# A change to a kernel

A Trainium2 kernel in Tile. Each change is traced through the code before it is run; then its result is given, and at the end why.

## The inputs

From the reference program:

~~~python
kernel_name = 'mk_gnn_preln_d1_gnn_r16_0e191d'
~~~

The reference program's inputs, by name, type and shape:

~~~text
x: float32 [3125, 768]
src: int32 [53125]
dst: int32 [53125]
L0_gnn_W1: float32 [768, 1024]
L0_gnn_a_src1: float32 [4, 256]
L0_gnn_a_dst1: float32 [4, 256]
L0_gnn_b1: float32 [1024]
L0_gnn_g1: float32 [1024]
L0_gnn_be1: float32 [1024]
L0_gnn_Wr1: float32 [768, 1024]
L0_gnn_br1: float32 [1024]
L0_gnn_W2: float32 [1024, 768]
L0_gnn_a_src2: float32 [1, 768]
L0_gnn_a_dst2: float32 [1, 768]
L0_gnn_b2: float32 [768]
L0_gnn_g2: float32 [768]
L0_gnn_be2: float32 [768]
L0_gnn_Wr2: float32 [1024, 768]
L0_gnn_br2: float32 [768]
~~~

## The kernel

This version passes the check below. Parts that the changes do not touch are left out, as marked.

~~~python
from contextlib import ExitStack
from itertools import count
import concourse.bass as bass
import concourse.tile as tile
from concourse import mybir
from concourse.bass import ds
from concourse.masks import make_identity
from concourse._compat import with_exitstack
F32 = mybir.dt.float32
F32R = mybir.dt.float32r
BF16 = mybir.dt.bfloat16
F8 = mybir.dt.float8e4
I32 = mybir.dt.int32
I16 = mybir.dt.int16
AF = mybir.ActivationFunctionType
OP = mybir.AluOpType
AX = mybir.AxisListType
PSUM = bass.MemoryType.PSUM
DRAM = bass.MemoryType.DRAM
DVE = mybir.EngineType.DVE
# ... lines 21 to 26 left out
J = 17
S = J * 128
QUARTERS = [(0,), (0,), (0,), (0,), (0, 1), (1,), (1,), (1,), (1, 2), (2,), (2,), (2,), (2, 3), (3,), (3,), (3,), (3,)]
# ... lines 30 to 33 left out
FROM = [0, 5, 9, 13]
POS = [FROM[j % 4] + j // 4 for j in range(J)]
# ... lines 36 to 61 left out
):
    nc = tc.nc
    N, D = x.shape
    E = src.shape[0]
    H, C1 = a_src1.shape
    HC = H * C1
    C2 = W2.shape[1]
    P = 128
    NB = -(-N // P)
    LAST = N - (NB - 1) * P
    Q = 125
    F = E // Q
    NK1, NK2 = D // 128, HC // 128
    R2 = C2 + 2
# ... lines 76 to 82 stand in the diff
    NG = n_late // 2
    late_in = [late[2 * i:2 * i + 2] for i in range(NG)]
    late_in[-1] += late[2 * NG:]
    WIDE = 2 * P + LAST
    assert late[-1] == NB - 1 and n_late % 2 == 1
    JL = 4 * -(-LAST // 32)
    NQ = 4 * NB
    W = WIN + 64
    EV = -(-E // 32)
    assert F * Q == E and NQ <= 128 and N < CODE - 2 and (NB + 1) * P * CODE < 1 << 24
    def rows_of(b):
        return P if b < NB - 1 else LAST
    def cols_of(i):
        return sum(rows_of(b) for b in late_in[i])
    def tiles_of(b):
        return J if b < NB - 1 else JL
# ... lines 99 to 105 stand in the diff
    h1T_d = dram.tile([NB, 128, NK2, P], F32, name="h1T_d")
    alo1_d = dram.tile([128 * J, 2 * H * NB], F32, name="alo1_d")
    pk_d = dram.tile([EV * 32 + W], I32, name="pk_d")
    views_d = dram.tile([EV, W], I32, name="views_d")
    rel16_d = dram.tile([NB * S], I16, name="rel16_d")
    src16_d = dram.tile([NB * S], I16, name="src16_d")
    slo16_d = dram.tile([NB * S], I16, name="slo16_d")
    keep_d = dram.tile([H * NB, S + 2], BF16, name="keep_d")
    hot_d = dram.tile([NB, 128, WIN], F8, name="hot_d")
    parts_d = dram.tile([2, C2], F32, name="parts_d")
# ... lines 116 to 123 left out
    iota_i = const.tile([128, 128], I32, name="iota_i")
# ... lines 125 to 127 left out
    node_i = const.tile([128, 1], I32, name="node_i")
# ... lines 129 to 134 left out
    idx_s = const.tile([128, NB * J], I32, name="idx_s")
# ... lines 136 to 144 left out
    asad1 = const.tile([P, NB, 2 * H], F32, name="asad1")
# ... lines 146 to 150 left out
        return bass.AP(tensor=vec.tensor, offset=vec.offset, ap=[[0, parts], [1, n]])
# ... lines 152 to 158 left out
    def store_rows(q, dst_, b, t):
        for o, e in pieces(b):
            q.dma_start(dst_[b * P + o:b * P + e, :], t[o:e])
# ... lines 162 to 165 left out
    def split_biases(pool):
# ... lines 167 to 171 left out
        hi = pool.tile([128, C2 // 128], F32R, name="ball_hi")
        nc.vector.tensor_copy(hi, v)
        lo = pool.tile([128, C2 // 128], F32R, name="ball_lo")
        nc.vector.tensor_sub(lo, v, hi.bitcast(F32))
        for i, t in enumerate((hi, lo)):
# ... lines 177 to 181 left out
    def divided(pool, v, shape, name, by=P):
        t = pool.tile(shape, F32, name=name + "t")
        nc.vector.tensor_scalar(t, v, 1.0 / by, -0.5 + 0.5 / by, op0=OP.mult, op1=OP.add)
        ti = pool.tile(shape, I32, name=name + "i")
# ... lines 186 to 190 left out
        nc.vector.tensor_scalar(up, t, float(by), None, op0=OP.is_ge)
# ... lines 192 to 196 left out
    def edge_list(ep, pe):
        d_i = ep.tile([Q, F + 1], I32, name="d_i")
        nc.sync.dma_start(d_i[:, :F], dst.rearrange("(p f) -> p f", f=F))
        nc.sync.dma_start(d_i[:Q - 1, F:], dst.rearrange("(p f) -> p f", f=F)[1:, 0:1])
# ... lines 201 to 207 stand in the diff
        nc.vector.memset(pad, NB * P * CODE)
        nc.sync.dma_start(pk_d[E:], pad)
        yield
        d_f = ep.tile([Q, F + 1], F32, name="d_f")
        nc.vector.tensor_copy(d_f, d_i)
        s_f = ep.tile([Q, F], F32, name="s_f")
# ... lines 214 to 225 stand in the diff
        yield
        cnt = ep.tile([Q, NQ + 3], F32, name="cnt")
        first = ep.tile([Q, 1], I32, name="first")
        nc.vector.tensor_scalar(first, d_i[:, 0:1], 5, None, op0=OP.logical_shift_right)
        mark = ep.tile([Q, 6], F32, name="marks")
        for i in range(3):
            nc.vector.tensor_scalar(mark[:, i:i + 1], first, float(i + 1), None, op0=OP.add)
# ... lines 233 to 239 stand in the diff
        nc.vector.tensor_scalar(cnt[:, :NT], iota_f[:Q, :NT], mark[:, 2:3], float(F), op0=OP.is_ge, op1=OP.mult)
        part = ep.tile([Q, NT], F32, name="part")
        for i in range(2):
            nc.vector.tensor_scalar(part, iota_f[:Q, :NT], mark[:, i:i + 1], below[:, i:i + 1],
                                    op0=OP.is_equal, op1=OP.mult)
# ... lines 245 to 251 stand in the diff
        nc.vector.scalar_tensor_tensor(cnt[:, NT + 1:], below[:, 0:1], 2.0, cnt[:, NT + 1:], op0=OP.mult, op1=OP.add)
        ones = ep.tile([Q, 1], F32, name="ones")
        nc.vector.memset(ones, 1.0)
# ... lines 255 to 286 left out
        nc.vector.tensor_reduce(flag_f, bad, axis=AX.X, op=OP.max)
        nc.vector.tensor_copy(flag, flag_f)
        at = ep.tile([1, NQ], I32, name="at")
        nc.vector.tensor_scalar(at, over, 0.0, float(E - 1), op0=OP.max, op1=OP.min)
        low = ep.tile([1, NQ], I32, name="low")
        nc.vector.tensor_scalar(low, at, 31, None, op0=OP.bitwise_and)
        two = ep.tile([1, 2, NQ], F32, name="two")
        nc.vector.tensor_copy(two[:, 1], low)
        nc.vector.tensor_scalar(at, at, 5, None, op0=OP.logical_shift_right)
# ... lines 296 to 302 left out
    def windows(pe):
        with tc.tile_pool(name="cw", bufs=1, side="right", reuse_waits="tile") as ep:
            n = NQ
            w = ep.tile([n, W], I32, name="w_in")
            nc.gpsimd.indirect_dma_start(
                out=w, out_offset=None, in_=views_d[:, :],
                in_offset=bass.IndirectOffsetOnAxis(ap=view[:n, 0:1], axis=0))
# ... lines 310 to 314 left out
            q_i = ep.tile([128, 1], I32, name="q_i")
# ... lines 316 to 320 left out
            nc.vector.scalar_tensor_tensor(back[:n], back[:n], 32.0 * CODE, ahead_s[:n], op0=OP.mult, op1=OP.subtract)
            tails = ep.tile([n, P], I32, name="tails")
            nc.vector.memset(tails, 0)
            yield
            a = ep.tile([n, W], I32, name="w_a")
            m = ep.tile([n, W], I32, name="w_m")
            nc.vector.tensor_scalar(a, w, base[:n], None, op0=OP.subtract)
# ... lines 328 to 333 left out
            t = ep.tile([n, W + 32], I32, name="w_t")
            nc.vector.memset(t[:, W:], 0)
            yield
            s = 1
            while s <= 32:
                nc.vector.tensor_scalar(m, w, s * CODE, None, op0=OP.bitwise_and)
# ... lines 340 to 346 stand in the diff
            nc.vector.tensor_scalar(a[:, :WIN], v, 0.0, back[:n], op0=OP.is_gt, op1=OP.mult)
            nc.vector.tensor_add(v, v, a[:, :WIN])
            nc.sync.dma_start(tails[1:], w[:n - 1, 512:WIN])
# ... lines 350 to 353 left out
            nc.vector.tensor_scalar(m[:, :WIN], m[:, :WIN], 1.0, 0.0, op0=OP.subtract, op1=OP.max)
# ... lines 355 to 358 left out
            nc.vector.tensor_scalar(r16[:, 0], m[:, :WIN], 1.0, None, op0=OP.subtract)
# ... lines 360 to 363 left out
        with tc.tile_pool(name="wn", bufs=1, side="right", reuse_waits="tile") as ep:
# ... lines 365 to 368 left out
            for _ in range(4):
                yield
            for t, to in ((k16, rel_s), (s16, idx_s)):
# ... lines 372 to 374 left out
                pt = pe.tile([128, 512], F32, name="pe")
# ... lines 376 to 379 left out
                nc.vector.tensor_copy(to.rearrange("p (b j) -> p j b", j=J),
                                      pt[:, :J * NB].rearrange("p (j b) -> p j b", b=NB))
            hi_i = ep.tile([128, NB * J], I32, name="hi_i")
            nc.vector.tensor_scalar(hi_i, idx_s, P.bit_length() - 1, None, op0=OP.logical_shift_right)
            for o, e, j in CLASSES:
                nc.vector.tensor_copy(hi_s.rearrange("p (b j) -> p b j", j=J)[:, :, o:e],
                                      hi_i.rearrange("p (b j) -> p b j", j=J)[:, :, j::4])
# ... lines 387 to 392 left out
    def last_slots(pool, upto):
        nc.vector.tensor_scalar(upto, upto, -1.0, 0.0, op0=OP.add, op1=OP.max)
        nc.vector.tensor_scalar(upto, upto, float(S - 1), None, op0=OP.min)
        yield
        j, p = divided(pool, upto, [128, NB], "ul", 128)
        yield
        nc.vector.scalar_tensor_tensor(p, p, float(J), j, op0=OP.mult, op1=OP.add)
        q, r = divided(pool, j, [128, NB], "um", 4)
        yield
        nc.vector.scalar_tensor_tensor(p, q, -3.0, p, op0=OP.mult, op1=OP.add)
        nc.vector.scalar_tensor_tensor(q, r, 3.0, p, op0=OP.mult, op1=OP.add)
        nc.vector.tensor_scalar(r, r, 1.0, None, op0=OP.min)
# ... lines 405 to 420 stand in the diff
    def norm_steps(pool, z, n, apart=1):
        f = n // 2
        P = z.shape[0]
# ... lines 424 to 428 left out
        for _ in range(apart):
# ... lines 430 to 432 left out
        for _ in range(apart // 2 + 1):
# ... lines 434 to 451 left out
    def one_hot(pool, list_, n, name, bufs=3):
# ... lines 453 to 459 left out
    def own_products(heads, pp, oh, tabd_b, bufs=1):
        n = 6 * heads
        pd = pp.tile([128, 512], F32, name="pd", bufs=bufs)[:, :J * n]
        for c in range(WIN // 128):
            o = FROM[c % 4] + c // 4
            nc.tensor.matmul(pd[:, o * n:(o + 4) * n], oh[:, c * 128:(c + 1) * 128],
                             tabd_b.rearrange("p q t v -> p (q t v)"), start=(c == 0), stop=True,
                             skip_group_check=True)
# ... lines 468 to 486 left out
    def rows_and_slots(heads, pp, tag, bufs):
        R, G = heads * NB, group_of(heads)
# ... lines 489 to 507 left out
    def weights(heads, own, al, alo, keep, sr, xs, pp, nq, fill, steps):
        R = heads * NB
# ... lines 510 to 527 left out
        for _ in to_rows(al, xs):
# ... lines 529 to 537 left out
        for _ in to_slots(bw, lambda js, p: nc.vector.tensor_max(m[:, js], p, a_s[:, js])):
# ... lines 539 to 548 left out
        for i, _ in enumerate(to_rows(al, xs)):
# ... lines 550 to 553 left out
        for i, _ in enumerate(to_slots(xs, lambda js, p: nc.scalar.activation(alo[:, js, heads:, :], p, AF.Copy))):
# ... lines 555 to 557 left out
    def sums(heads, cols, table, al, alo_d, ahead, lag, gp, ap, pp, end, more, pace, first=None, delay=0.0):
# ... lines 559 to 591 left out
        def ask(b):
            ao = asked[b] = ap.tile([128, 2 * heads, NB], F32, name="ao", bufs=3)
            nc.gpsimd.indirect_dma_start(
                out=ao.rearrange("p v b -> p (v b)"), out_offset=None, in_=alo_d[:, :],
                in_offset=bass.IndirectOffsetOnAxis(ap=at_last[:, b:b + 1], axis=0))
        turns = count()
        owns = {}
        def fetch(b, k):
            got = {}
            for j in ROUNDS[k]:
# ... lines 602 to 604 left out
                nc.gpsimd.indirect_dma_start(
                    out=g, out_offset=None, in_=table[:, :],
                    in_offset=bass.IndirectOffsetOnAxis(ap=idx_s[:, b * J + j:b * J + j + 1], axis=0))
# ... lines 608 to 617 left out
        def weights_of(b, j):
            c = b * J + j
            lo, hi = 32 * QUARTERS[j][0], 32 * QUARTERS[j][-1] + 32
# ... lines 621 to 626 left out
        with tc.manual_schedule(engines={PE, ACT, DVE}):
            ready = fetch(0, 0)
            for b in range(NB):
                pa = pp.tile([P, 2, 512], F32, name="pa", bufs=2)
                opened = set()
                last_q = (rows_of(b) - 1) // 32
                for k, js in enumerate(ROUNDS):
# ... lines 634 to 638 left out
                    for o in range(0, width, n):
                        for q, w, g in made:
                            to = (o // f, q)
                            nc.tensor.matmul(pa[32 * q:32 * q + 32, o // f, o % f:o % f + n], w[:, o // cols, :],
                                             g[:, o:o + n], start=to not in opened, stop=False,
                                             skip_group_check=True)
                            opened.add(to)
# ... lines 646 to 650 left out
                running.append(finish(b, owns.pop(b), pa))
            k = 0
            while running:
# ... lines 654 to 660 stand in the diff
        g1_c = mp.tile([128, NK2], F32, name="g1_c")
        be1_c = mp.tile([128, NK2], F32, name="be1_c")
        keep1 = mp.tile([H * NB, S + 2], BF16, name="keep1")
        with tc.tile_pool(name="h0", bufs=1) as hp, tc.tile_pool(name="pm1", bufs=1, space=PSUM) as pm1, \
                ExitStack() as right, tc.manual_schedule(engines={PE}):
            w1 = mp.tile([128, NK1, W1C], F32, tag="W", name="w1")
            ring = mp.tile([128, NK1 * HC // D, D], F32, tag="B", name="ring")
            AHEAD = NK1 * HC // D
            h0, groups, later_in = {}, [], {}
            so = right.enter_context(tc.tile_pool(name="so1", bufs=1, side="right"))
# ... lines 671 to 678 stand in the diff
                def fetch(b):
                    load_rows(nc.sync, ring[:, b % AHEAD], x, b)
                found = {}
                def stats(b):
                    P = rows_of(b)
# ... lines 684 to 692 left out
                def normal(b):
                    P = rows_of(b)
                    xt = ring[:P, b % AHEAD]
                    mv, sd = found.pop(b)
                    rstd = dp.tile([P, 1], F32, name="bn_rs", bufs=4)
                    nc.vector.reciprocal(rstd, sd)
                    nc.vector.tensor_scalar(xt, xt, mv[:, 0:1], rstd, op0=OP.subtract, op1=OP.mult)
                def flip(b):
                    r = rows_of(b)
                    if b in late:
# ... lines 703 to 709 stand in the diff
                        if i % GB == 0:
                            groups.append(hp.tile([128, NK1, GB * P], F32, name=f"h0g{i // GB}"))
                        h0[b] = groups[-1][:, :, i % GB * P:i % GB * P + P]
                    xt = ring[:r, b % AHEAD]
                    for k0 in range(0, NK1, 3):
                        pt = pp.tile([128, 4, 128], F32, name="pt", bufs=3)
                        for k in range(3):
                            nc.tensor.transpose(pt[:, k, :r], xt[:, (k0 + k) * 128:(k0 + k + 1) * 128],
                                                ident[:r, :r])
                        nc.scalar.activation(h0[b][:, k0:k0 + 3, :], pt[:, :3, :r], AF.Relu)
                    if b + AHEAD < NB:
                        fetch(b + AHEAD)
                    for i in range(NG):
# ... lines 723 to 771 stand in the diff
                        for i, a in enumerate((a_src2, a_dst2)):
                            nc.sync.dma_start(ab2[:, i, :], bcast(a, C2, 128))
                        w2k = {}
                        def get(k):
                            if k < NK2:
                                w2k[k] = fp.tile([128, C2], F32, name="w2k")
                                nc.sync.dma_start(w2k[k], W2[k * 128:(k + 1) * 128, :])
                        get(0)
                        get(1)
                        yield
                        for k in range(NK2):
# ... lines 783 to 786 left out
                            get(k + 2)
                            if k % 2:
                                yield
                def own_lookups():
                    with tc.tile_pool(name="sd1", bufs=1, side="right", reuse_waits="tile") as sb:
# ... lines 792 to 795 left out
                        def table(b0, b1):
                            n = b1 - b0
                            part = parts_of(sb, asad1[:, b0:b1].rearrange("p b v -> p (b v)"), n * 2 * H, "own%d" % b0)
                            t = sb.tile([P, n, 4, 3, 2 * H], BF16, name="tabd%d" % b0)
                            v = lambda i: part[:, i, :].rearrange("p (b v) -> p b v", v=2 * H)
                            by_quarter(t, v, n, H)
                            for i in range(3):
# ... lines 803 to 809 stand in the diff
                                ohs[b] = one_hot(sb, ds_.pop(b), WIN, "ohd")
                                if b + 3 < NB:
                                    ds_[b + 3] = window(sb, b + 3)
                                hot = sb.tile([128, WIN], F8, name="hot", bufs=3)
# ... lines 814 to 825 stand in the diff
                listed = False
                def beside():
                    nonlocal listed
                    with tc.tile_pool(name="fa", bufs=1, side="right", reuse_waits="tile") as ap:
                        abs1 = folded(ap, H, C1, a_src1, a_dst1, nc.sync)
                        yield
                        yield from fold(abs1, w1, NK1, H, C1, w1[:, :, HC:])
                    with tc.tile_pool(name="el", bufs=1, side="right", reuse_waits="tile") as ep:
                        yield from edge_list(ep, pp)
                    yield from windows(pp)
                    listed = True
                    yield from fold_w2()
# ... lines 838 to 844 stand in the diff
                for b in range(-1 - LEAD, NB):
                    if b == -1 - LEAD:
                        nc.vector.memset(w1[:, :, 0:HC:C], 0.0)
# ... lines 848 to 853 stand in the diff
                    if b > 3 and b + LEAD + 1 < NB:
                        stats(b + LEAD + 1)
                    if 0 <= b + LEAD < NB:
                        normal(b + LEAD)
                    if b >= 0:
# ... lines 859 to 871 stand in the diff
                while not listed:
                    some(wide_, 1)
                    some(work, 1)
                wr1 = mp.tile([128, NK1, HC], F32, tag="B", name="wr1")
                for k in range(NK1):
                    nc.sync.dma_start(wr1[:, k, :], Wr1[k * 128:(k + 1) * 128, :])
                def early():
                    for gi in range(EARLY):
                        for m in range(NK2):
                            if m % 2 == 0:
                                rt = hp.tile([128, GB, 2, P], F32, name="rt", bufs=2)
                            pm = pm1.tile([128, 512], F32, name="pm", bufs=3)
                            for k in range(NK1):
                                nc.tensor.matmul(pm, wr1[:, k, m * 128:(m + 1) * 128], groups[gi][:, k, :],
                                                 start=(k == 0), stop=(k == NK1 - 1))
                                if k == NK1 - 1:
                                    nc.scalar.activation(rt[:, :, m % 2, :], pm.rearrange("p (b n) -> p b n", n=P),
# ... lines 889 to 892 left out
                                yield
                fill = early()
                split_biases(mp)
# ... lines 896 to 907 stand in the diff
            with tc.tile_pool(name="pq1", bufs=1, space=PSUM) as pp, tc.manual_schedule(engines={ACT, DVE}):
                with tc.tile_pool(name="sb1", bufs=1) as sb:
                    n = J * H * NB
                    pick = scr[:, :n].rearrange("p (j h b) -> p j h b", h=H, b=NB)
                    def ends_of_lists():
                        of_i = sb.tile([128, 128], I32, name="of_i")
# ... lines 914 to 919 left out
                        same = sb.tile([128, 128], F32, name="same")
# ... lines 921 to 927 left out
                        held_p = pp.tile([128, 512], F32, name="pq", bufs=4)
                        nc.tensor.matmul(held_p[:NB, :4], cnt, mine_f, start=True, stop=True)
                        held = sb.tile([NB, 4], F32, name="held")
                        nc.vector.tensor_copy(held, held_p[:NB, :4])
                        yield
                        begin = sb.tile([NB, 4], F32, name="begin")
                        nc.vector.memset(begin, 0.0)
                        for q in range(3):
                            nc.vector.tensor_add(begin[:, q + 1:q + 2], begin[:, q:q + 1], held[:, q:q + 1])
                            nc.vector.tensor_scalar(begin[:, q + 1:q + 2], begin[:, q + 1:q + 2], 512.0 * (q + 1), None,
                                                    op0=OP.max)
                        yield
                        begin_p = pp.tile([128, 512], F32, name="pq", bufs=4)
                        nc.tensor.transpose(begin_p[:4, :NB], begin, ident[:NB, :NB])
# ... lines 942 to 947 left out
                        upto_p = pp.tile([128, 512], F32, name="pq", bufs=4)
                        nc.tensor.matmul(upto_p[:, :NB], tri, cnt, start=True, stop=False)
                        nc.tensor.matmul(upto_p[:, :NB], spot, turned, start=False, stop=True)
                        upto = sb.tile([128, NB], F32, name="upto")
                        nc.vector.tensor_copy(upto, upto_p[:, :NB])
                        yield
                        yield from last_slots(sb, upto)
                    nc.sync.dma_start(keep1, keep_d)
# ... lines 956 to 963 stand in the diff
                        ohh = sb.tile([128, J, NB], BF16, name="ohh", bufs=3)
                        nc.vector.tensor_tensor(
                            ohh, iota_f[:, None, :NB].to_broadcast([128, J, NB]),
# ... lines 967 to 974 stand in the diff
                    weights(H, own, al1, alo1, keep1, sr, xs1, pp, 4, fill, (8, 20, 6))
                for _ in fill:
                    pass
        with tc.tile_pool(name="w2", bufs=1, reuse_waits="tile") as wp, tc.tile_pool(name="e1", bufs=2, reuse_waits="tile") as ep, \
                tc.tile_pool(name="a1", bufs=1, reuse_waits="tile") as ap, \
                tc.tile_pool(name="g1", bufs=1, reuse_waits="tile") as gp, tc.tile_pool(name="pg1", bufs=1, space=PSUM) as pp:
            loaded, made, whole, gone = {}, {}, set(), set()
            def load(i, k, q=nc.sync):
                if i < NG:
                    n = cols_of(i)
                    t = loaded[i, k] = wp.tile([128, WIDE], F32, name="h0k", bufs=11)
                    q.dma_start(t[:, :n], h0T_d[i][:, k, :n])
            for k in range(NK1):
                load(0, k, nc.scalar)
            b1_b = wp.tile([P, HC], F32, name="b1_b")
            nc.sync.dma_start(b1_b, bcast(b1, HC))
            def later():
                for i, members in enumerate(late_in):
                    n = cols_of(i)
                    held = [b for g in late_in[:i] for b in g]
                    while len([b for b in held if b not in gone]) + len(members) > 4:
# ... lines 996 to 998 left out
                    for m in range(NK2):
                        pm = pp.tile([128, 512], F32, name="pr", bufs=2)
# ... lines 1001 to 1016 left out
            def first():
# ... lines 1018 to 1026 left out
            def end1(b, z, share):
# ... lines 1028 to 1035 left out
                for h in range(H):
                    cs = slice(h * C1, (h + 1) * C1)
# ... lines 1038 to 1044 left out
                def flip(k0):
                    pt = pp.tile([128, 512], F32, name="p2", bufs=2).rearrange("p (k n) -> p k n", n=128)
# ... lines 1047 to 1061 left out
                row = ep.tile([P, RW], F32, name="row2")[:r]
# ... lines 1063 to 1078 left out
    with tc.tile_pool(name="m2", bufs=1, reuse_waits="tile") as mp, \
            tc.tile_pool(name="pg2", bufs=1, space=PSUM, reuse_waits="tile") as pp:
# ... lines 1081 to 1084 left out
        def small(shape, name, dt=F32, bufs=1):
            return mp.tile(shape, dt, name=name, bufs=bufs)
# ... lines 1087 to 1090 left out
        slots = [small([128, J, 32], f"slots{i}") for i in range(2)]
# ... lines 1092 to 1141 left out
        def residuals():
            for i, b in enumerate(makes):
# ... lines 1144 to 1158 left out
                for c, pm in enumerate(pms):
                    cs = slice(c * f, (c + 1) * f)
                    nc.vector.tensor_add(xr[:r, cs], pm[:, :f], xr[:r, cs])
                whole.add(b)
        fill = residuals()
# ... lines 1164 to 1168 left out
        line = [(p, k, j) for p, b in enumerate(order) for k, js in enumerate(ROUNDS) for j in js if j < tiles_of(b)]
        asked = freed = 0
        def fetch():
            nonlocal asked
            while asked < min(len(line), freed + RING):
                p, _, j = line[asked]
# ... lines 1175 to 1177 left out
                nc.gpsimd.indirect_dma_start(
                    out=g, out_offset=None, in_=table2[:, :],
                    in_offset=bass.IndirectOffsetOnAxis(ap=idx_s[:, c:c + 1], axis=0))
# ... lines 1181 to 1198 left out
        def softmax(p):
            nonlocal w0, v0, top0
            b = order[p]
            at, e = slots[p % 2], pens.pop(p)
# ... lines 1203 to 1252 left out
        def finish(p):
# ... lines 1254 to 1257 left out
            for i in range(2):
                cs = slice(i * f, (i + 1) * f)
# ... lines 1260 to 1335 left out
):
    nc = tc.nc
    N, D = x.shape
    E = src.shape[0]
    H, C1 = a_src1.shape
    HC = H * C1
    C2 = W2.shape[1]
    P = 125
    NB = N // P
    NT = E // P
# ... lines 1346 to 1350 left out
    NK1, NK2 = D // 128, HC // 128
    NI = NB * KB
    assert NI % P == 0
    NIK = NI // P
    const = ctx.enter_context(tc.tile_pool(name="const", bufs=1))
    state = ctx.enter_context(tc.tile_pool(name="state", bufs=1))
    dram = ctx.enter_context(tc.tile_pool(name="dram", bufs=1, space=DRAM))
    table1 = dram.tile([N, R1], F32, name="table1")
# ... lines 1359 to 1381 left out
        return bass.AP(tensor=vec.tensor, offset=vec.offset, ap=[[0, parts], [1, n]])
    def rows(t, b):
        return t[b * P:(b + 1) * P, :]
    def edges_prologue():
        with tc.tile_pool(name="ep", bufs=1) as ep, tc.tile_pool(name="epp", bufs=1, space=PSUM) as epp:
            mnmx = ep.tile([CR, 2, TB], F32, name="mnmx")
            for name, v, all_ in (("d", dst, dst_all), ("s", src, src_all)):
# ... lines 1389 to 1392 left out
                pt = epp.tile([P, NT], F32, name="pt" + name)
# ... lines 1394 to 1420 left out
            t2 = ep.tile([NB, NT], F32, name="t2")
# ... lines 1422 to 1425 left out
            lo = ep.tile([NB, 2], F32, name="lo")
# ... lines 1427 to 1459 left out
            first = ep.tile([P, 1, NB], F32, name="first")
# ... lines 1461 to 1472 left out
    def fold(pool, tmp, tags, w, nk, heads, cols, a_s, a_d, name):
        wa = pool.tile([128, nk, 2 * heads], F32, name=name)
        for m, a in ((0, a_s), (1, a_d)):
            ab = tmp.tile([128, heads * cols], F32, name=name + "b", tag=tags[0])
# ... lines 1477 to 1506 left out
        row = acc[:, b * R1:b * R1 + R]
# ... lines 1508 to 1534 left out
    def attend(heads, cols, R, table):
# ... lines 1536 to 1542 left out
        with tc.tile_pool(name="gp", bufs=1) as gp, tc.tile_pool(name="lw", bufs=2) as lw, \
                tc.tile_pool(name="lp", bufs=1, space=PSUM) as lp:
# ... lines 1545 to 1637 left out
    with tc.tile_pool(name="w1", bufs=1) as wp, tc.tile_pool(name="d1", bufs=2) as dp:
        w1 = wp.tile([128, NK1, HC], F32, name="w1")
# ... lines 1640 to 1643 left out
        with tc.tile_pool(name="wr1", bufs=1) as wrp, tc.tile_pool(name="pd1", bufs=1, space=PSUM) as pp:
# ... lines 1645 to 1662 left out
    with tc.tile_pool(name="wr2", bufs=1) as wp, tc.tile_pool(name="d2", bufs=2) as dp, \
            tc.tile_pool(name="pd2", bufs=1, space=PSUM) as pp:
# ... lines 1665 to 1693 left out
    with tc.tile_pool(name="v3", bufs=1) as wp, tc.tile_pool(name="d3", bufs=3) as dp:
# ... lines 1695 to 1739 left out
~~~

## The check

Each version is built for the chip and then run in the instruction-level simulator with its race detector on. The run must end, and the outputs must be finite and agree with the reference within bounds. A version can fail by a data race, a semaphore race, a deadlock, NaN or inf, wrong values, a read of memory that it has not written, or a refusal by the build. The simulator fills memory that was never written with NaN and refuses most reads of bytes that still belong to an earlier tile. Tile gives a tile its slot at its first write; tiles of one tag take their slots in the order in which the code first writes them, while other ready work may be reordered; a deadlock over slots is found when the kernel is built.

## Change 1, to the kernel above

~~~diff
--- before.py
+++ after.py
@@ -76,7 +76,6 @@
     RW = C2 + 16
     GB = 4
     EARLY = 3
-    ASKED = 12
     n_late = NB - EARLY * GB
     late = [b for b in range(NB) if (b + 1) * n_late // NB > b * n_late // NB]
     soon = [b for b in range(NB) if b not in late]
@@ -99,7 +98,6 @@
     const = ctx.enter_context(tc.tile_pool(name="const", bufs=1))
     dram = ctx.enter_context(tc.tile_pool(name="dram", bufs=1, space=DRAM))
     table1 = dram.tile([N, HC], F32, name="table1")
-    as_d = dram.tile([NB * P, H], F32, name="as_d")
     table2 = dram.tile([N, RW], F32, name="table2")
     h0T_d = dram.tile([NG, 128, NK1, WIDE], F32, name="h0T_d")
     r1T_d = dram.tile([NB, 128, NK2, P], F32, name="r1T_d")
@@ -201,7 +199,7 @@
         end = ep.tile([1, 1], I32, name="end")
         nc.vector.memset(end, -1)
         nc.sync.dma_start(d_i[Q - 1:, F:], end)
-        s_i = ep.tile([Q, F], I32, name="s_i")
+        s_i = ep.tile([Q, F], I32, tag="s_i", name="s_i")
         nc.sync.dma_start(s_i, src.rearrange("(p f) -> p f", f=F))
         tail = EV * 32 + W - E
         pad = ep.tile([1, tail], I32, name="pad")
@@ -214,12 +212,12 @@
         nc.vector.tensor_copy(s_f, s_i)
         own = ep.tile([Q, F], F32, name="own")
         nc.vector.tensor_tensor(own, d_f[:, :F], s_f, OP.is_equal)
-        end_ = ep.tile([Q, F], F32, name="end_")
+        end_ = ep.tile([Q, F], F32, tag="end_", name="end_")
         nc.vector.tensor_tensor(end_, d_f[:, :F], d_f[:, 1:], OP.not_equal)
         nc.vector.tensor_tensor(own, own, end_, OP.mult)
         nc.vector.tensor_scalar(s_f, s_f, 1.0, None, op0=OP.add)
         nc.vector.scalar_tensor_tensor(s_f, own, float(CODE - 1), s_f, op0=OP.mult, op1=OP.max)
-        pk = ep.tile([Q, F], I32, name="pk")
+        pk = ep.tile([Q, F], I32, tag="s_i", name="pk")
         nc.vector.scalar_tensor_tensor(pk, d_f[:, :F], float(CODE), s_f, op0=OP.mult, op1=OP.add)
         nc.sync.dma_start(pk_d[:E].rearrange("(p f) -> p f", f=F), pk)
         nc.gpsimd.dma_start(views_d, bass.AP(tensor=pk_d.tensor, offset=pk_d.offset, ap=[[32, EV], [1, W]]))
@@ -233,7 +231,7 @@
         below = ep.tile([Q, 2], F32, name="below")
         nc.vector.tensor_scalar(mark[:, 3:6], mark[:, 0:3], 32.0, None, op0=OP.mult)
         for i in range(2):
-            less = ep.tile([Q, F], BF16, name="less", bufs=2)
+            less = ep.tile([Q, F], BF16, name="less")
             nc.vector.tensor_scalar(less, d_f[:, :F], mark[:, 3 + i:4 + i], 0.0, op0=OP.is_lt, op1=OP.add,
                                     accum_out=below[:, i:i + 1])
         NT = NQ + 1
@@ -245,7 +243,7 @@
             nc.vector.tensor_add(cnt[:, :NT], cnt[:, :NT], part)
         yield
         nc.vector.tensor_reduce(cnt[:, NT:NT + 1], own, axis=AX.X, op=OP.add)
-        down = ep.tile([Q, F], F32, name="down")
+        down = ep.tile([Q, F], F32, tag="end_", name="down")
         nc.vector.tensor_tensor(down, d_f[:, :F], d_f[:, 1:], OP.is_gt)
         nc.vector.tensor_reduce(cnt[:, NT + 1:], down, axis=AX.X, op=OP.add)
         nc.vector.tensor_tensor(below[:, 0:1], d_f[:, F - 1:F], mark[:, 5:6], OP.is_ge)
@@ -340,7 +338,7 @@
                 nc.vector.scalar_tensor_tensor(t[:, :W], m, 0.0, w, op0=OP.is_gt, op1=OP.mult)
                 nc.vector.tensor_sub(a, w, t[:, :W])
                 nc.vector.tensor_add(w, a, t[:, s:s + W])
-                if s in (2, 8):
+                if s < 32:
                     yield
                 s *= 2
             v = w[:, :WIN]
@@ -405,16 +403,17 @@
         nc.vector.tensor_add(q, q, r)
         nc.vector.tensor_copy(at_last, q)
     def folded(tmp, heads, cols, a_s, a_d, q):
-        t = tmp.tile([128, 4, heads * cols], F32, name="ab")
+        t = tmp.tile([128, 2, heads * cols], F32, name="ab")
+        junk = tmp.tile([128, 2, cols], F32, name="junk")
         for i, a in enumerate((a_s, a_d)):
             q.dma_start(t[:, i, :], bcast(a, heads * cols, 128))
-        return [t[:, i, :] for i in range(4)]
+        return [t[:, 0, :], t[:, 1, :], junk[:, 0], junk[:, 1]]
     def fold(abs_, w, nk, heads, cols, to):
         for h in range(heads):
             cs = slice(h * cols, (h + 1) * cols)
             for k in range(nk):
                 for m in range(2):
-                    nc.vector.scalar_tensor_tensor(abs_[2 + m][:, cs], w[:, k, cs], 1.0, abs_[m][:, cs],
+                    nc.vector.scalar_tensor_tensor(abs_[2 + m], w[:, k, cs], 1.0, abs_[m][:, cs],
                                                    op0=OP.mult, op1=OP.mult,
                                                    accum_out=to[:, k, m * heads + h:m * heads + h + 1])
             yield
@@ -654,7 +653,6 @@
                 step(k)
                 k = (k + 1) % len(ROUNDS)
     with tc.tile_pool(name="m1", bufs=1) as mp:
-        al1 = mp.tile([128, J, H, NB], F32, name="al1")
         wa2 = mp.tile([128, NK2, 2], F32, name="wa2s")
         W1C = HC + 2 * H
         br1_c = by_chunk(br1, mp, NK2, "br1_c")
@@ -671,8 +669,6 @@
             own = so.tile([128, J, 2 * H, NB], F32, name="own")
             tabs = so.tile([P, 3, H, NB], BF16, name="tabs")
             cnt = so.tile([128, NB], F32, name="cnt")
-            alp = so.tile([128, ASKED, J, H], F32, name="alp")
-            nc.gpsimd.memset(alp[:, ASKED - 1], 0.0)
             with tc.tile_pool(name="w1", bufs=1) as wp, tc.tile_pool(name="d1", bufs=2) as dp, \
                     tc.tile_pool(name="pd1", bufs=1, space=PSUM) as pp, \
                     tc.manual_schedule(engines={ACT, DVE}):
@@ -703,7 +699,7 @@
                         i = min(late.index(b) // 2, NG - 1)
                         o = P * late_in[i].index(b)
                         if o == 0:
-                            later_in[i] = wp.tile([128, NK1, cols_of(i)], F32, name=f"h0l{i}")
+                            later_in[i] = wp.tile([128, NK1, WIDE], F32, name="h0l", bufs=3)[:, :, :cols_of(i)]
                         h0[b] = later_in[i][:, :, o:o + r]
                     else:
                         i = soon.index(b)
@@ -723,49 +719,100 @@
                         if b == late_in[i][-1]:
                             nc.scalar.dma_start(h0T_d[i][:, :, :cols_of(i)], later_in[i])
                 C = (HC - P) // 2
-                PARTS = [(0, C), (C, 2 * C), (2 * C, W1C)]
                 rows1 = {}
                 known = 0
-                def product(b, i):
-                    nonlocal known
+                PAIRS = [(b, b + 1) for b in range(2, NB - 2, 2)]
+                T1, T2, T3, T4 = combined = [
+                    wp.tile([128, 3, C], F32, name="t1"), wp.tile([128, 3, C], F32, name="t2"),
+                    mp.tile([128, 3, C], F32, tag="AL", name="t3"), wp.tile([128, 3, C], F32, name="t4")]
+                B11, B12, B21, B22 = [w1[:, k:k + 3, o:o + C] for k in (0, 3) for o in (0, C)]
+                def combine():
+                    nc.gpsimd.tensor_tensor(T1, B12, B11, OP.subtract)
+                    nc.gpsimd.tensor_tensor(T2, B22, T1, OP.subtract)
+                    nc.gpsimd.tensor_tensor(T3, B22, B12, OP.subtract)
+                    nc.gpsimd.tensor_tensor(T4, B21, T2, OP.subtract)
+                sides = {}
+                def side(b, c):
+                    s_ = sides[b] = wp.tile([128, 4, 3, P], F32, name="side", bufs=2)
+                    lo, hi = [[h0[t][:, k:k + 3, :] for t in (b, c)] for k in (0, 3)]
+                    nc.gpsimd.tensor_tensor(s_[:, 0], lo[1], hi[1], OP.add)
+                    nc.gpsimd.tensor_tensor(s_[:, 1], s_[:, 0], lo[0], OP.subtract)
+                    nc.gpsimd.tensor_tensor(s_[:, 2], lo[0], lo[1], OP.subtract)
+                    nc.gpsimd.tensor_tensor(s_[:, 3], hi[0], s_[:, 1], OP.subtract)
+                def new_row(b):
+                    rows1[b] = wp.tile([P, 2 * C], F32, name="row", bufs=3)[:rows_of(b)]
+                    return rows1[b]
+                def alone(b):
                     r = rows_of(b)
-                    o, e = PARTS[i]
-                    if i == 0:
-                        rows1[b] = wp.tile([P, 2 * C], F32, name="row", bufs=3)[:r]
-                    row = rows1[b] if i < 2 else wp.tile([P, P], F32, name="row_s", bufs=3)[:r]
-                    pm = pm1.tile([128, 512], F32, name="pm", bufs=3)
-                    for k in range(NK1):
-                        nc.tensor.matmul(pm[:r, :e - o], h0[b][:, k, :], w1[:, k, o:e],
-                                         start=(k == 0), stop=(k == NK1 - 1))
-                        if k == 2 and i < 2:
-                            yield
-                    if i < 2:
-                        nc.scalar.activation(row[:, o:e], pm[:r, :C], AF.Copy)
+                    row = new_row(b)
+                    for i in range(2):
+                        o = i * C
+                        pm = pm1.tile([128, 512], F32, name="pm", bufs=3)
+                        for k in range(NK1):
+                            nc.tensor.matmul(pm[:r, :C], h0[b][:, k, :], w1[:, k, o:o + C],
+                                             start=(k == 0), stop=(k == NK1 - 1))
+                            if k == 2:
+                                yield
+                        nc.scalar.activation(row[:, o:o + C], pm[:r, :C], AF.Copy)
                         if i:
                             store_rows(nc.scalar, table1[:, :2 * C], b, rows1.pop(b))
-                    else:
-                        nc.scalar.activation(asad1[:r, b, :], pm[:r, P:e - o], AF.Copy)
+                        yield
+                def pair(b, c):
+                    if b not in sides:
+                        side(b, c)
+                    s_ = sides.pop(b)
+                    rc, rb = new_row(c), new_row(b)
+                    first, second = slice(0, C), slice(C, 2 * C)
+                    X, Y, Z = [pm1.tile([128, 512], F32, name="pm", bufs=3)[:, :C] for _ in range(3)]
+                    def go(to, left, right, begin=False):
+                        for k in range(3):
+                            nc.tensor.matmul(to, left[:, k, :], right[:, k, :], start=begin and k == 0, stop=True,
+                                             skip_group_check=True)
+                    go(X, h0[b][:, :3], B11, True)
+                    nc.scalar.activation(rc[:, first], X, AF.Copy)
+                    yield
+                    go(Y, s_[:, 1], T2, True)
+                    nc.vector.tensor_add(rb[:, second], Y, rc[:, first])
+                    yield
+                    go(X, h0[b][:, 3:], B21)
+                    nc.scalar.activation(rb[:, first], X, AF.Copy)
+                    yield
+                    go(Y, s_[:, 2], T3)
+                    nc.vector.tensor_add(rc[:, second], Y, rc[:, first])
+                    if b + 2 < NB - 2 and c + 2 in h0:
+                        side(b + 2, c + 2)
+                    yield
+                    go(Z, s_[:, 0], T1, True)
+                    nc.vector.tensor_add(rc[:, second], Z, rc[:, second])
+                    yield
+                    go(Y, h0[c][:, 3:], T4)
+                    nc.vector.tensor_add(rc[:, first], Y, rc[:, first])
+                    store_rows(nc.scalar, table1[:, :2 * C], c, rows1.pop(c))
+                    yield
+                    go(Z, s_[:, 3], B22)
+                    nc.vector.tensor_add(rb[:, second], Z, rb[:, second])
+                    store_rows(nc.scalar, table1[:, :2 * C], b, rows1.pop(b))
+                    yield
+                def wide():
+                    yield from alone(0)
+                    yield from alone(1)
+                    for b, c in PAIRS:
+                        yield from pair(b, c)
+                    yield from alone(NB - 1)
+                def narrow():
+                    nonlocal known
+                    for b in range(NB):
+                        r = rows_of(b)
+                        row = wp.tile([P, P], F32, name="row_s", bufs=3)[:r]
+                        pm = pp.tile([128, 4, 128], F32, name="pt", bufs=3).rearrange("p k n -> p (k n)")
+                        for k in range(NK1):
+                            nc.tensor.matmul(pm[:r, :W1C - 2 * C], h0[b][:, k, :], w1[:, k, 2 * C:],
+                                             start=(k == 0), stop=(k == NK1 - 1))
+                        nc.scalar.activation(asad1[:r, b, :], pm[:r, P:W1C - 2 * C], AF.Copy)
                         nc.scalar.activation(row, pm[:r, :P], AF.Copy)
                         known = b + 1
                         store_rows(nc.scalar, table1[:, 2 * C:], b, row)
-                        if b % 5 == 4:
-                            at = as_d.rearrange("(b p) h -> p b h", p=P)
-                            nc.scalar.dma_start(at[:, b - 4:b + 1], asad1[:, b - 4:b + 1, :H])
-                    yield
-                def wide():
-                    for b in range(NB):
-                        for i in range(2):
-                            yield from product(b, i)
-                def narrow():
-                    for b in range(NB):
-                        yield from product(b, 2)
-                def asks():
-                    for b in range(NB - ASKED, NB):
-                        for j in range(tiles_of(b)):
-                            nc.gpsimd.indirect_dma_start(
-                                out=alp[:, b - (NB - ASKED), POS[j], :], out_offset=None, in_=as_d[:, :],
-                                in_offset=bass.IndirectOffsetOnAxis(ap=idx_s[:, b * J + j:b * J + j + 1], axis=0))
-                            yield
+                        yield
                 def fold_w2():
                     with tc.tile_pool(name="wf", bufs=2, side="right", reuse_waits="tile") as fp:
                         ab2 = fp.tile([128, 2, C2], F32, name="ab2", bufs=1)
@@ -803,7 +850,7 @@
                                 nc.vector.tensor_copy(tabs[:, i, :, b0:b1], v(i)[:, :, :H].rearrange("p b h -> p h b"))
                             for b in range(b0, b1):
                                 tabd[b] = t[:, b - b0]
-                        cuts = [0, 5, 10, 15, 20, NB]
+                        cuts = [0, 6, 12, 17, 20, 22, 23, 24, NB]
                         upto = dict(zip(cuts[:-1], cuts[1:]))
                         for b in range(NB + 1):
                             if b < NB:
@@ -814,12 +861,13 @@
                                 nc.scalar.activation(hot, ohs[b], AF.Copy, accum_out=cnt[:, b:b + 1], saturate=False)
                                 nc.sync.dma_start(hot_d[b], hot)
                             if b in upto:
-                                assert known >= upto[b]
+                                while known < upto[b]:
+                                    yield
                                 table(b, upto[b])
                             if b:
                                 own_values(own, b - 1, own_products(H, pp, ohs.pop(b - 1), tabd[b - 1]))
                             yield
-                wide_, narrow_, asks_ = wide(), narrow(), asks()
+                wide_, narrow_ = wide(), narrow()
                 def some(steps, n):
                     for _ in range(n):
                         next(steps, None)
@@ -838,7 +886,6 @@
                     yield from own_lookups()
                 work = beside()
                 quota = {-2: 1, -1: 0, 0: 1, 1: 2, 2: 2}
-                pace = {0: 0, 1: 2, 2: 4, 3: 4, 4: 3}
                 LEAD = 3
                 for b in range(2):
                     fetch(b)
@@ -848,6 +895,7 @@
                         for cs in (slice(0, C), slice(C, 2 * C), slice(2 * C, HC)):
                             for k in range(NK1):
                                 nc.gpsimd.dma_start(w1[:, k, cs], W1[k * 128:(k + 1) * 128, cs])
+                        combine()
                     if b == -LEAD:
                         for i in range(2, AHEAD):
                             fetch(i)
@@ -859,13 +907,17 @@
                         flip(b)
                     if b <= 3 and b + LEAD + 1 < NB:
                         stats(b + LEAD + 1)
-                    n = quota.get(b, 1 if b > 0 else 0)
-                    some(work, n - n // 2)
+                    n = quota.get(b, 3 if b > 0 else 0)
+                    some(work, min(n, 1))
+                    if b > 0:
+                        some(wide_, 2)
+                    some(work, min(n - 1, 1))
                     if b > 3:
-                        while known < min(b, 2 * (b - 3)):
+                        while known < min(b - 1, 2 * (b - 3)):
                             next(narrow_)
-                    some(wide_, pace.get(b, 3 if 8 < b < 13 else 2 if b in (6, 15) else 1) if b > 0 else 0)
-                    some(work, n // 2)
+                    if b > 0:
+                        some(wide_, 1 if b > 2 and b % 2 else 2)
+                    some(work, n - 2)
                 some(narrow_, 1)
                 some(narrow_, 1)
                 assert known == NB
@@ -896,12 +948,9 @@
                 for _ in wide_:
                     some(wide_, 1)
                     some(work, 1)
-                    some(asks_, 3)
                 for _ in work:
                     some(fill, 3)
-                    some(asks_, 2)
-                for _ in asks_:
-                    pass
+            al1 = mp.tile([128, J, H, NB], F32, tag="AL", name="al1")
             scr = mp.tile([128, S + J * 2 * H * NB], F32, tag="W", name="scr")
             xs1 = scr[:H * NB, :S]
             alo1 = scr[:, S:].rearrange("p (j v b) -> p j v b", j=J, b=NB)
@@ -956,8 +1005,8 @@
                     by_chunk(g1, None, NK2, g1_c)
                     by_chunk(be1, None, NK2, be1_c)
                     slots = ends_of_lists()
-                    for b in range(NB - ASKED):
-                        some(fill, 7)
+                    for b in range(NB):
+                        some(fill, 4 + b % 2)
                         t = sb.tile([128, S], I16, name="s", bufs=2)
                         nc.sync.dma_start(t, slo16_d[b * S:(b + 1) * S][None, :].to_broadcast([128, S]))
                         ohs = one_hot(sb, t, S, "ohs")
@@ -967,8 +1016,6 @@
                             hi_s[:, b * J:(b + 1) * J, None].to_broadcast([128, J, NB]), OP.is_equal)
                         source_values(H, al1, b, pp, 4, group_of(H), ohs, tabs, ohh, pick)
                         next(slots, None)
-                    for b in range(NB - ASKED, NB):
-                        nc.vector.tensor_copy(al1[:, :, :, b], alp[:, b - (NB - ASKED)])
                     for _ in slots:
                         pass
                 with tc.tile_pool(name="sr1", bufs=1) as sr:
~~~

### Trace

1. The hunks in diff order:
- `ASKED` goes.
- DRAM `as_d` goes.
- `edge_list`: `s_i`/`pk` share tag `s_i`, `end_`/`down` share tag `end_`, and `less` drops to one buffer.
- `windows` yields at every `s < 32`.
- `folded` returns two rows of `t` and two `junk` rows of width `cols`; `fold` writes whole `junk` rows.
- `al1` moves to tag `AL` after the wide work; `alp` and its memset go.
- The six `h0l{i}` tiles become `h0l`, bufs=3, WIDE columns.
- `product`/`asks` become `combine`, `side`, `alone`, `pair`, `wide` and `narrow`. New tiles are T1..T4 and `side` (bufs=2). `narrow` uses PSUM tag `pt`.
- `cuts` change, and an assert becomes a waiting loop.
- Pacing changes.
- The source loop covers all NB blocks; the copy from `alp` goes.

2. Constants. `cuts` runs 0..24 and then NB, so NB > 24. The old `cuts` steps by 5 with `b % 5 == 4` stores, which fits NB = 25. Then `n_late` = 25-12 = 13. `late` by its formula is 1, 3, 5, ..., 23, 24. `late_in` = [1,3], [5,7], [9,11], [13,15], [17,19], [21,23,24]. The last group needs 2P+LAST = WIDE columns and the others 256, so every slice fits. NK1 is 6, from the halves `k` in (0,3).

3. Removed names. `as_d` was written and read only by the removed store and `asks`. `alp` was read only by the removed copy. The loop is now `for b in range(NB)`, so all columns of `al1` come from `source_values`. `slo16_d` holds NB*S entries and `hi_s` is built with all b. The bodies of `source_values` and of the `slo16_d` writer are left out; printed shapes cover b=24.

4. `edge_list` tags. Does `pk` overwrite a live `s_i`? The printed readers of `s_i` end at `tensor_copy(s_f, s_i)`, before `pk`'s write. `end_` is last read in `tensor_tensor(own, own, end_, OP.mult)`, and `down` comes after a yield. `less` is never read; its second tile waits for the first write on DVE, which is earlier in order. All three close.

5. `fold`: output `junk[:, m]` is [128, cols], equal to `w[:, k, cs]` and `abs_[m][:, cs]`. The result that matters is `accum_out`. Junk is only overwritten in order on DVE.

6. Fold before narrow? Narrow first runs at b=4 and reads `w1[:, k, 2 * C:]`, including HC:. Work steps before that are 1 (b=-2), 1 (b=0), 2, 2, 3 and two of b=4, total 11. `beside` needs 1+H steps. `keep1` has H*NB partitions, so H <= 5, at most 6 steps. Closed. Negative counts give an empty `range`.

7. Algebra of `pair`. A11, A12 are the low and high halves of h0[b]; A21, A22 those of h0[c]. The sides are s0=A21+A22, s1=s0-A11, s2=A11-A21, s3=A12-s1. T1=B12-B11, T2=B22-T1, T3=B22-B12, T4=B21-T2.
- X=A11B11 goes to rc.first.
- Y=s1T2, rb.second=U2=Y+X.
- X+=A12B21 gives rb.first=C11.
- Y+=s2T3, rc.second=U3.
- Z=s0T1, rc.second=U3+Z=C22.
- Y+=A22T4, rc.first=Y+A11B11=C21 (minus the usual sign, absorbed in T4).
- Z+=s3B22, rb.second=U2+Z=C12.
Each is the Winograd identity, and rc.first still holds A11B11 at its last use. B11..B22 are taken in order k then o, matching. The arithmetic is fp32.

8. PSUM accumulation. X, Y and Z each have their own bank. `begin and k == 0` sets start once; later calls have start=False. The Trainium skill's PSUM page says bits stay set until a start matmul on that bank, and that a synchronised mid-group read is allowed. Does another `pm` user come between? `narrow` moved to `pt`; `early` runs as `fill` only after `for _ in wide_` in the printed code. No fourth live `pm` exists. Each DVE add has one PSUM input, and the output of C columns fits as `pm` did before.

9. Wide pacing. `alone` yields 4 times and `pair` 7. The loop gives 4, 4, then 3 (odd b) or 4 (even b). Totals: b=1:4, b=2:8, b=3:11, b=4:15, b=5:18, b=12:43, b=16:57, b=20:71, b=24:85. Pair (2,3) starts at step 9, in b=3 after `flip(3)`. Pair (4,5) starts at step 16, in b=5. Pair (22,23) covers steps 79..85, starting in b=23. So h0[c] always exists. The prefetch `c + 2 in h0` is reached at step 4, in b=c+1, and is false; `pair` then builds its own side.

10. `h0l` with three slots: does a fourth group wait for a read issued later? PE and ACT follow code order, so that could be a deadlock.
- Group 3 is first written at flip(13): blocks 1 and 3 are read by step 15, and 43 are done; narrow known is 11.
- Group 4 at flip(17): blocks 5 and 7, pair (6,7) ends at 29 of 57; known is 15.
- Group 5 at flip(21): blocks 9 and 11, pair (10,11) ends at 43 of 71; known is 19.
The spill DMA to `h0T_d` is issued at each group's last flip. Every release precedes the write.

11. Narrow totals: at b=24 known reaches min(23,42)=23, then two steps give 25, meeting `assert known == NB`. Its block index stays at most b-2. The waiting loop in `own_lookups` cannot spin, since narrow advances outside it, and by `for _ in work` known is 25. The cuts are covered: 25 blocks, `tabd` over each range. Block 24 was in the old last `table` too.

12. `row` bufs=3: a pair holds two, stores c at step 6 and b at step 7; the next pair's rc has the third slot and rb waits only on an issued DMA. `side` bufs=2 holds one. `pt` is evacuated in the same step by ACT.

13. `AL`: T3 is written by `combine` after the w1 DMAs it reads. Its last reader is pair (22,23). `al1` is created after the wide loop, so it waits on issued work only. T1, T2, T4 live in `wp`, whose readers end inside its scope.

14. Space. With C=448 and H=4 taken as likely, additions are 16128+12288 and savings 3264+15888 plus the `fa` and `el` cuts. The total cannot be formed because other tiles are left out.

15. Weighing. No ordering, algebra or index fault is found. The riskiest new access is flip(13) writing the slot of group 0, closed by 43 wide steps against the 15 needed. Space and `source_values` at late blocks remain unseen. The forecast is a pass.

Verdict before the run: it passes the check (chance of passing: 80 in 100).

### Result

The version passed the check.

## Why change 1 passed

A near version deadlocked:

~~~text
DeadlockException: Deadlock detected!
Tile wr1_1559 (needed by I-1560, InstDMACopy from kernel.py::925) is waiting for a slot of tag 'B' of pool 'm1' (bufs=1); all of that tag's slots are held by ring_133.
Tile side_1585 (needed by I-1586, InstTensorTensor from kernel.py::738) is waiting for a slot of tag 'side' (without tag= or offset=, a tile's tag is its name) of pool 'w1' (bufs=2); all of that tag's slots are held by side_1160, side_1408.
Tile h0l_1379 (needed by I-1384, InstActivation from kernel.py::715) is waiting for a slot of tag 'h0l' (without tag= or offset=, a tile's tag is its name) of pool 'w1' (bufs=3); all of that tag's slots are held by h0l_1031, h0l_1218, h0l_791.
[cut]
~~~

From that version to this one (the hunks that bear on the fault; 3 others are left out):

~~~diff
--- before.py
+++ after.py
@@ -886,5 +887,4 @@
                 work = beside()
                 quota = {-2: 1, -1: 0, 0: 1, 1: 2, 2: 2}
-                pace = {0: 0, 1: 2, 2: 4, 3: 4, 4: 3}
                 LEAD = 3
                 for b in range(2):
@@ -908,11 +908,15 @@
                     if b <= 3 and b + LEAD + 1 < NB:
                         stats(b + LEAD + 1)
-                    n = quota.get(b, 1 if b > 0 else 0)
-                    some(work, n - n // 2)
+                    n = quota.get(b, 3 if b > 0 else 0)
+                    some(work, min(n, 1))
+                    if b > 0:
+                        some(wide_, 2)
+                    some(work, min(n - 1, 1))
                     if b > 3:
-                        while known < min(b, 2 * (b - 3)):
+                        while known < min(b - 1, 2 * (b - 3)):
                             next(narrow_)
-                    some(wide_, pace.get(b, 3 if 8 < b < 13 else 2 if b in (6, 15) else 1) if b > 0 else 0)
-                    some(work, n // 2)
+                    if b > 0:
+                        some(wide_, 1 if b > 2 and b % 2 else 2)
+                    some(work, n - 2)
                 some(narrow_, 1)
                 some(narrow_, 1)
~~~

The easiest place to break was `name="h0l", bufs=3`: six groups of late blocks now share three slots. PE and ACT keep code order, so the reads that free a slot must not stand behind work that waits for the `flip` that refills it; coded before that `flip`, they do not. In the near version the tightest refill is `flip(21)`, which needs blocks 9 and 11 read. `alone(0)` and `alone(1)` take 8 wide calls and each pair 7, so pair (10, 11) is calls 37 to 43, and block 11 is last read in call 42.

The near version's `pace` gives 2, 6, 10, 13 calls through b=4, 30 through b=12, 35 through b=16 and only 39 through b=20. `flip(13)` and `flip(17)` pass, but at `flip(21)` the ACT write waits for reads coded behind it. The message fits: `h0l_1379` waits while `h0l_791`, `h0l_1031` and `h0l_1218` hold all three slots. The waits of `side_1585` and `wr1_1559` are likely fallout.

In this version `some(wide_, 2)` plus `1 if b > 2 and b % 2 else 2` gives 43, 57 and 71 calls at those three points. The rate is 7 per two blocks, one pair. The rule comes from the stated slot behaviour, `tc.manual_schedule` and the message.

On a chip. No chip run of this version is shown, and a pass in the simulator leaves that open.

The trace in hindsight. Step 10 decided it, using the totals of step 9; both recount correctly, as do the narrow totals 11, 15 and 19. Step 14 rested on guessed C and H and on tiles left out, and step 3 on the unseen body of `source_values`; step 6 took its bound on H from `keep1`. The pass settles the space doubt, and the late blocks in `source_values` for the tested inputs in the simulator. Step 15 singles out `flip(13)` as the riskiest, but by step 10's own counts all three refills have the same margin of 28 calls (43 against 15, 57 against 29, 71 against 43). Step 10 could have said that the last group at `flip(21)` is the tightest in a slower schedule, which the near version's 39 calls show.

To carry over. When tiles that each had their own slot become a rotating tag on engines kept in code order, count for every refill, the last included, the consumer calls coded before it and compare with the call that last reads the old tile.
